# A change to a kernel

A Trainium2 kernel in raw Bass. Each change is traced through the code before it is run; then its result is given, and at the end why.

## The inputs

From the reference program:

~~~python
kernel_name = 'mk_seq_preln_d2_jaxref_r8_a732f0'
~~~

The reference program's inputs, by name, type and shape:

~~~text
L0_attn_resid_pre: float32 [2, 512, 256]
L0_attn_W_Q: float32 [16, 256, 128]
L0_attn_W_K: float32 [16, 256, 128]
L0_attn_W_V: float32 [16, 256, 128]
L0_attn_W_O: float32 [16, 128, 256]
L0_attn_b_Q: float32 [16, 128]
L0_attn_b_K: float32 [16, 128]
L0_attn_b_V: float32 [16, 128]
L0_attn_b_O: float32 [256]
L0_ffn_gate_weight: float32 [16, 256]
L0_ffn_expert_bias: float32 [16]
L0_ffn_gate_proj: float32 [16, 128, 256]
L0_ffn_up_proj: float32 [16, 128, 256]
L0_ffn_down_proj: float32 [16, 256, 128]
L0_ffn_shared_gate: float32 [128, 256]
L0_ffn_shared_up: float32 [128, 256]
L0_ffn_shared_down: float32 [256, 128]
L1_attn_q_w: float32 [256, 256]
L1_attn_k_w: float32 [256, 256]
L1_attn_v_w: float32 [256, 256]
L1_attn_q_b: float32 [256]
L1_attn_k_b: float32 [256]
L1_attn_v_b: float32 [256]
L1_attn_out_w: float32 [256, 256]
L1_attn_out_b: float32 [256]
L1_ffn_gate_w: float32 [16, 256]
L1_ffn_expert_bias: float32 [16]
L1_ffn_w_gate: float32 [16, 128, 256]
L1_ffn_w_up: float32 [16, 128, 256]
L1_ffn_w_down: float32 [16, 256, 128]
L1_ffn_sw_gate: float32 [128, 256]
L1_ffn_sw_up: float32 [128, 256]
L1_ffn_sw_down: float32 [256, 128]
~~~

## The kernel

This version passes the check below. Parts that the changes do not touch are left out, as marked.

~~~python
import itertools
from contextlib import ExitStack
import numpy as np
import concourse.bass as bass
from concourse import mybir
ALU = mybir.AluOpType
ACT = mybir.ActivationFunctionType
AX = mybir.AxisListType
F32 = mybir.dt.float32
F32R = mybir.dt.float32r
BF16 = mybir.dt.bfloat16
P = 128
B, S, D = 2, 512, 256
T = B * S
NT = T // P
QT = S // P
DC = D // P
# ... lines 18 to 22 left out
E, I = 16, 128
# ... lines 24 to 43 left out
def build_program(nc, a, out):
    es = ExitStack()
    with es:
        sems = {}
        def sem(name):
            if name not in sems:
                sems[name] = es.enter_context(nc.semaphore(name))
            return sems[name]
# ... lines 52 to 57 left out
        x = sb("x", [P, NT, D])
        ident = sb("ident", [P, P])
        xn = sb("xn", [P, NT, D])
        xT_at = cursor[0]
        xT_hi = sb("xT_hi", [P, DC, T], F32R)
        xT_lo = sb("xT_lo", [P, DC, T], F32R)
        stats = sb("stats", [P, NT, 6])
        meanvar = sb("meanvar", [P, NT, 2])
        vareps = sb("vareps", [P, NT])
        rstd = sb("rstd", [P, NT])
        minus_half = sb("minus_half", [P, NT])
# ... lines 69 to 97 left out
        ones_r = sb("ones_r", [P, S], F32R)
# ... lines 99 to 104 left out
            r.gu = sb(f"gu{f}", [P, 2, S])
            r.guw = sb(f"guw{f}", [P, 2, S])
            r.hid_at = cursor[0]
            r.hid = [sb(f"hid{f}_{p}", [P, 2, S], F32R) for p in ("hi", "lo")]
        def ffn_small(r):
            r.gw = [sb(f"gw_{p}", [P, DC, E], F32R) for p in ("hi", "lo")]
            r.score = sb("score", [P, 2, QT, E])
            r.onep = sb("onep", [P, QT, E])
            r.biased = sb("biased", [P, QT, E])
            r.pairsum = sb("pairsum", [P, QT * GROUPS, 6])
            r.gscore = sb("gscore", [P, QT, GROUPS])
            r.ggt = sb("ggt", [P, QT, GROUPS * GROUPS])
            r.geq = sb("geq", [P, QT, GROUPS * GROUPS])
            r.grank = sb("grank", [P, QT * GROUPS])
            r.gkeep = sb("gkeep", [P, QT * GROUPS])
            r.gpen = sb("gpen", [P, QT * GROUPS])
            r.masked = sb("masked", [P, QT, E])
            r.best = sb("best", [P, QT, 8])
            r.above = sb("above", [P, QT, E])
            r.nabove = sb("nabove", [P, QT])
            r.runs = sb("runs", [P, 5, QT, 2 * E])
            r.fits = sb("fits", [P, QT, E])
            r.chosen = sb("chosen", [P, QT, E])
            r.wsum = sb("wsum", [P, QT])
            r.wsume = sb("wsume", [P, QT])
            r.wrec = sb("wrec", [P, QT])
            r.cw = sb("cw", [P, 2, QT, E])
            r.cwT = sb("cwT", [E, S])
            r.sexp = sb("sexp", [E, S])
        ff = [Tiles(), Tiles()]
        small = Tiles()
        cursor[0] = region
        w1_raw = sb("w1_raw", [P, 6, DC, D])
        early1 = cursor[0]
        w1 = [sb(f"w1_{p}", [P, 5, DC, D], F32R) for p in ("hi", "lo")]
        cos1 = sb("cos1", [P, S])
        sin1 = sb("sin1", [P, S])
        b1 = sb("b1", [P, 4, DC])
        bv1 = sb("bv1", [P, D])
        rc, rs, rr = (sb(f"{name}", [P, 2, S]) for name in ("rc", "rs", "rr"))
        qk1 = [sb(f"qk1_{p}", [P, 2, DC, S], F32R) for p in ("hi", "lo")]
        early1_end = cursor[0]
        cursor[0] = early1
        ffn_large(ff[1], 1)
        assert cursor[0] <= early1_end
        cursor[0] = early1_end
        qs = sb("qs", [P, 6, S], F32R)
        ks = sb("ks", [P, 6, S], F32R)
        nm1 = sb("nm1", [P, 2, 4 * QT])
        nm_s = sb("nm_s", [P, 2, 8 * QT], F32R)
        nmT = sb("nmT", [8 * QT, 2, P], F32R)
        rd = sb("rd", [P, QT, 4])
        vx = [sb("vx_0", [P, QT, H1, 2 * DH1])]
        late = cursor[0]
        ffn_large(ff[0], 0)
        late_end = cursor[0]
        cursor[0] = ff[0].hid_at
        bv_rows = sb("bv_rows", [P, H0 * DH0])
        assert cursor[0] <= late_end and late >= l0_end
        cursor[0] = late_end
        ffn_small(small)
        assert cursor[0] <= nc.sbuf_usable_end
        cursor[0] = late
        vx.append(sb("vx_1", [P, QT, H1, 2 * DH1]))
        zst = sb("zst", [P, 2, S])
        znT = sb("znT", [P, QT, 2, 4 * DH1])
        zc = sb("zc", [P, B * DC, S])
        e1 = sb("e1", [P, 2 * QT, S])
        assert cursor[0] <= late_end
        ps = es.enter_context(nc.psum_tensor("ps", [P, 8, BANK], F32))
        cw_dram = [nc.dram_tensor(f"cw_dram{k}", (E, T), F32).ap() for k in range(2)]
        stk_dram = [nc.dram_tensor(f"stk_{t}", (N1 * P, S), F32).ap() for t in ("q", "k")]
        def known(v):
            return isinstance(v, int)
        def wait(eng, name, value):
            if not known(value) or value > 0:
                eng.wait_ge(sem(name), value)
        def valid(n, count):
            return not known(n) or 0 <= n < count
        def ln_stats(dve, k, h):
# ... lines 185 to 191 stand in the diff
            for t in tiles:
                dve.wait_ge(sem("ln_stats"), k * NT + t + 1)
                dve.bn_aggr(meanvar[:, t, :], stats[:, t, :]).then_inc(sem("ln_aggr"), 1)
            dve.wait_ge(sem("ln_aggr"), k * NT + (h + 1) * QT)
            dve.tensor_scalar(vareps[:, tiles.start:tiles.stop], meanvar[:, tiles.start:tiles.stop, 1], LN_EPS, None,
                              ALU.add).then_inc(sem("ln_var"), 1)
        def ln_xn(dve, k, h):
            dve.wait_ge(sem("ln_rstd"), 2 * k + h + 1)
            for t in range(h * QT, (h + 1) * QT):
                dve.tensor_scalar(xn[:, t, :], x[:, t, :], meanvar[:, t, 0:1], rstd[:, t:t + 1],
                                  ALU.subtract, ALU.mult).then_inc(sem("xn"), 1)
        RING_T = ((2, 0), (2, 1), (3, 0))
# ... lines 204 to 210 stand in the diff
                dve.wait_ge(sem("xT_hi"), 2 * DC * k + g + 1)
                dve.tensor_tensor(xT_lo[:, c, h * S:(h + 1) * S], ps[:, ln_bank(k, h, c), :],
                                  fp(xT_hi[:, c, h * S:(h + 1) * S]), ALU.subtract).then_inc(sem("xT_lo"), 1)
        def ln_pool(pool, k, halves=(0, 1)):
            if k == 0 and 0 in halves:
                pool.memset(minus_half[:, :], -0.5).then_inc(sem("half"), 1)
                pool.wait_ge(sem("half"), 1)
            for h in halves:
                pool.wait_ge(sem("ln_var"), 2 * k + h + 1)
                pool.tensor_tensor(rstd[:, h * QT:(h + 1) * QT], vareps[:, h * QT:(h + 1) * QT], minus_half[:, h * QT:(h + 1) * QT],
                                   ALU.pow).then_inc(sem("ln_rstd"), 1)
        def ln_pe(pe, k, halves=(0, 1)):
            if k == 0:
                pe.wait_ge(sem("ident"), 16)
            for h in halves:
                for c in range(DC):
                    pe.wait_ge(sem("xn"), k * NT + QT * (h + 1))
                    if (k, h) in RING_T:
                        bank_wait(pe, "xT", DC * (2 * k + h) + c)
                    for t in range(QT):
                        last = pe.transpose(ps[:, ln_bank(k, h, c), t * P:(t + 1) * P],
                                            xn[:, h * QT + t, c * P:(c + 1) * P], ident[:, :])
                    last.then_inc(sem("xT_ps"), 1)
        def ln_act(act, k, halves=(0, 1)):
            for half in halves:
                for c in range(DC):
                    act.wait_ge(sem("xT_ps"), 2 * DC * k + DC * half + c + 1)
                    act.activation(xT_hi[:, c, half * S:(half + 1) * S], ps[:, ln_bank(k, half, c), :], ACT.Copy).then_inc(sem("xT_hi"), 1)
        ROW = [slice(S - P * (qi + 1), S) for qi in range(QT)]
        QORDER = (3, 2, 0, 1)
        SPOT = {3: (4, 0), 2: (3, 0), 0: (3, 3 * P), 1: (2, 0)}
        TSPOT = {0: (7, 0), 1: (3, P), 3: (3, 0), 2: (4, 2 * P)}
        TGROUP = ((0,), (1, 3), (2,))
        def of_tile(n, qi):
            return QT * (n - 1) + QORDER.index(qi) + 1
        def of_pair(n, t):
            return 2 * (n - 1) + t + 1
        def of_group(n, g):
            return len(TGROUP) * (n - 1) + g + 1
        def a0_pe(pe, i):
            if valid(i + 2, N0):
                n = i + 2
                b = n // H0 if known(n) else batch[0]
                wait(pe, "wqk_lo", n + 1)
                for t in range(2):
# ... lines 256 to 261 stand in the diff
            if valid(i + 1, N0):
                n = i + 1
                wait(pe, "q_rot", 2 * n + 2)
                for qi in QORDER:
                    wait(pe, "sgn", of_tile(n, qi))
                    if qi == 1:
                        wait(pe, "v0", halves_by(i - 1))
                    bank, col = SPOT[qi]
                    pe.matmul(ps[:, bank, col:col + P * (qi + 1)], q_rot[:, par(1), 0, qi * P:(qi + 1) * P],
                              q_rot[:, par(1), 1, 0:P * (qi + 1)], start=True, stop=True).then_inc(sem("s"), 1)
            if valid(i - 1, N0):
                n = i - 1
                first = known(n) and n % H0 == 0
                wait(pe, "z_lo", n + 1)
                wait(pe, "wo_lo", n + 1)
                if first and n == 0:
                    pe.wait_ge(sem("bv_rows"), 2)
                if first and n > 0:
                    wait(pe, "o_ev", 2)
                for t in range(QT):
                    for j, (pw, pz) in enumerate(PARTS):
                        last = pe.matmul(ps[:, t // 2, t % 2 * D:(t % 2 + 1) * D], z0[pz][:, t * P:(t + 1) * P], wo[pw][:, :],
                                         start=first and t % 2 == 0 and j == 0, stop=j == 2, skip_group_check=True)
                last.then_inc(sem("o"), 1)
            if valid(i, N0):
                n = i
                wait(pe, "w", QT * n + QT)
                wait(pe, "z_lo", n)
                for g, js in enumerate(TGROUP):
                    if g:
                        wait(pe, "sgn", of_tile(min(n + 2, N0) if known(n) else n + 2, (0, 3)[g - 1]))
                    for j in js:
                        bank, col = TSPOT[j]
                        for qi in range(j, QT):
                            kc = (QT - 1 - qi + j) * P
                            last = pe.transpose(ps[:, bank, col + (qi - j) * P:col + (qi - j + 1) * P],
                                                w[:, qi, kc:kc + P], ident[:, :])
                    last.then_inc(sem("wT_ps"), 1)
            if valid(pair_head(i), N0):
# ... lines 301 to 306 stand in the diff
                    t = 2 * odd() + t2
                    for j in range(3 * DC):
                        c, (pw, px) = j // 3, PARTS[j % 3]
                        last = pe.matmul(ps[:, 2, t2 * D:(t2 + 1) * D], (xT_hi, xT_lo)[px][:, c, b * S + t * P:b * S + (t + 1) * P],
                                         wv[pw][:, slot_of(2 - odd()), c, :, :].rearrange("p k d -> p (k d)"),
                                         start=j == 0, stop=j == 3 * DC - 1)
                last.then_inc(sem("v_ps"), 1)
            if known(i) and i == N0 - 1:
                pe.wait_ge(sem("wT_ev"), 3 * i + 2)
                down(pe, 0, 0)
            if valid(i, N0):
                n = i
                wait(pe, "v0", n + 2 - odd())
                wait(pe, "wT_ev", 3 * n + 3)
                for j in range(QT):
                    last = pe.matmul(ps[:, 7, j * P:S], v0[:, slot_of(0), j, odd() * DH0:(odd() + 1) * DH0], wT[:, j, j * P:S],
                                     start=j == 0, stop=j == QT - 1, skip_group_check=True)
                last.then_inc(sem("pv"), 1)
        def a0_act(act, i):
            if valid(i + 2, N0):
                n = i + 2
                for t in range(2):
                    wait(act, "q_ps", of_pair(n + 1, t))
                    wait(act, "q_sin", of_pair(n, t))
                    act.activation(q_in[:, t, :], ps[:, 5 + t, :], ACT.Identity,
                                   bias=bqkv0[:, t, bass.ds(n, 1)]).then_inc(sem("q_ev"), 1)
            if valid(i + 3, N0):
                n = i + 3
                wait(act, "wqk_ld", 16 * (n + 1))
                wait(act, "q_ps", 2 * n)
                act.activation(wqk[0][:, :, :, :], wqk_raw[:, :, :, :], ACT.Copy).then_inc(sem("wqk_hi"), 1)
            if valid(i + 1, N0):
                n = i + 1
                for qi in QORDER:
                    wait(act, "s", of_tile(n + 1, qi))
                    if qi == 2:
                        wait(act, "s", of_tile(n + 1, 0))
                    wait(act, "ex", of_tile(n, qi))
                    bank, col = SPOT[qi]
                    src = ps[:, bank, col:col + P * (qi + 1)]
                    act.activation(sabs[:, qi, ROW[qi]], src, ACT.Abs, scale=SCALE0).then_inc(sem("sabs"), 1)
                    wait(act, "w", of_tile(n - 1, qi))
                    act.activation(sgn[:, par(1), qi, ROW[qi]], src, ACT.Sign).then_inc(sem("sgn"), 1)
            if valid(i, N0):
                n = i
                wait(act, "pv", n)
                for g, js in enumerate(TGROUP):
                    wait(act, "wT_ps", of_group(n + 1, g))
                    for j in js:
                        bank, col = TSPOT[j]
                        last = act.activation(wT[:, j, j * P:S], ps[:, bank, col:col + S - j * P], ACT.Copy)
                    last.then_inc(sem("wT_ev"), 1)
            if valid(i, N0):
                n = i
                wait(act, "wo_ld", 16 * (n + 1))
                wait(act, "o", n)
                act.activation(wo[0][:, :], wo_raw[:, :], ACT.Copy).then_inc(sem("wo_hi"), 1)
            if known(i) and i == H0:
                for k in range(2):
                    act.activation(xn[:, 2 * k:2 * k + 2, :].rearrange("p t d -> p (t d)"), ps[:, k, :], ACT.Copy).then_inc(sem("o_ev"), 1)
            if valid(i + 1, N0):
                n = i + 1
                for qi in QORDER:
                    wait(act, "nmax", of_tile(n + 1, qi))
                    wait(act, "w", of_tile(n, qi))
                    act.activation(ex[:, qi, ROW[qi]], sabs[:, qi, ROW[qi]], ACT.Exp,
                                   bias=nmax[:, qi:qi + 1]).then_inc(sem("ex"), 1)
            if valid(i, N0):
                n = i
                wait(act, "pv", n + 1)
                wait(act, "o", n)
                act.activation(z0[0][:, :], ps[:, 7, :], ACT.Copy).then_inc(sem("z_hi"), 1)
            if not known(i) or i not in (-3, -2):
                wv_high(act, i)
        def wv_high(act, i):
            if valid(i + 4, N0):
                n = i + 4
                wait(act, "wv_ld", 16 * (n + 1))
                wait(act, "v_ps", i + 2 - odd())
                act.activation(wv[0][:, slot_of(4), :, odd(), :], wv_raw[:, :, :], ACT.Copy).then_inc(sem("wv_hi"), 1)
        def v_rows(dve, i):
            if valid(pair_head(i), N0):
                n = pair_head(i)
                col = (n % H0 if known(n) else n - batch[0] * H0) * DH0
                wait(dve, "v_ps", halves_by(i))
                wait(dve, "pv", i - odd())
                if known(i) and i in (-2, 2):
                    dve.wait_ge(sem("bv_rows"), 1 if i < 0 else 2)
                dve.tensor_tensor(v0[:, slot_of(2 - odd()), 2 * odd():2 * odd() + 2, :],
                                  ps[:, 2, :].rearrange("p (t d) -> p t d", t=2),
                                  bv_rows[:, bass.ds(col, 2 * DH0)].unsqueeze(1).broadcast_to([P, 2, 2 * DH0]),
# ... lines 398 to 442 left out
        def wqk_low(pool, i):
            if valid(i + 3, N0):
                n = i + 3
                if known(i) and i == -3:
# ... lines 447 to 450 left out
        def a0_pool(pool, i):
            if known(i):
                wqk_low(pool, i)
            if known(i) and i == -3:
# ... lines 455 to 469 left out
            if not known(i):
                wqk_low(pool, i)
            if known(i) and N0 - 4 <= i <= N0 - 2:
                ew_low(pool, 0, i - (N0 - 4))
            if valid(i, N0):
                n = i
                wait(pool, "wo_hi", n + 1)
                if not known(i):
                    wait(pool, "den", QT * (n + 2))
                pool.tensor_tensor(wo[1][:, :], wo_raw[:, :], fp(wo[0][:, :]), ALU.subtract).then_inc(sem("wo_lo"), 1)
            if valid(i + 4, N0):
                n = i + 4
                wait(pool, "wv_hi", n + 1)
                if known(i) and i == -4:
# ... lines 484 to 486 left out
        def a0_sp(sp, i):
            def head(n):
                return n % H0 if known(n) else n - batch[0] * H0
# ... lines 490 to 499 left out
            if not known(i):
# ... lines 501 to 506 left out
            if valid(i + 4, N0):
# ... lines 508 to 511 left out
                if known(i):
# ... lines 513 to 546 left out
        def ones_sp(sp, t, g):
            rows = stk_dram[t].rearrange("(b h r) s -> b h r s", b=B, r=STK)
            sp.wait_ge(sem("ones"), 1)
            for h in range(B):
                sp.dma_start(rows[h, g * H1 // 2:(g + 1) * H1 // 2, ROWS_S:STK, :],
                             fp(ones_r[:, :])).then_inc(sem("ones_st"), 16)
        def a0_at_pool(pool, i):
            if i == -3:
                pool.wait_ge(sem("tab0"), 80)
            if H0 - 5 <= i < H0 - 1:
                t = 2 * (i - (H0 - 5))
                pool.wait_ge(sem("bo_row"), 1)
                pool.wait_ge(sem("xn"), NT)
# ... lines 560 to 577 left out
        def warm(pe, count, bank, src):
            for _ in range(count):
                pe.matmul(ps[:, bank, :], src[:, 0:P], src[:, 0:S], start=True, stop=True)
# ... lines 581 to 585 left out
        def bias_rows_act(act, k):
            act.wait_ge(sem("bv_ps"), k + 1)
            act.activation(bv_rows[:, 8 * k * DH0:8 * (k + 1) * DH0], ps[:, BV_BANK[k]:BV_BANK[k] + 2, :].rearrange("p b s -> p (b s)"),
                           ACT.Copy).then_inc(sem("bv_rows"), 1)
        def a0_at_pe(pe, i):
            if i == -2:
# ... lines 592 to 598 left out
                warm(pe, 7, 3, ones_r)
# ... lines 600 to 619 left out
            if i == -1:
                pe.wait_ge(sem("bo_row"), 1)
                pe.wait_ge(sem("xT_lo"), 2 * DC)
# ... lines 623 to 782 left out
        def logits(pe, f, h):
            pe.wait_ge(sem("xT_lo"), DC * (2 * (2 * f + 1) + h + 1))
# ... lines 785 to 788 left out
            for j in range(3 * DC):
                c, (pw, px) = j // 3, PARTS[j % 3]
                last = pe.matmul(ps[0:E, Y_BANK[f, h][0], :], small.gw[pw][:, c, :], half_of((xT_hi, xT_lo)[px][:, c, :], h),
# ... lines 792 to 824 left out
        def gate(pe, f, i):
            m, h = ITEMS[i]
            pe.wait_ge(sem("xT_lo"), DC * (2 * (2 * f + 1) + h + 1))
# ... lines 828 to 833 left out
            for j in range(3 * DC):
                c, (pw, px) = j // 3, PARTS[j % 3]
                last = pe.matmul(ps[:, gu_pair(f, i)[0], :], ff[f].ew[pw][:, i % EW_SLOTS, c * P:(c + 1) * P],
                                 half_of((xT_hi, xT_lo)[px][:, c, :], h), start=j == 0, stop=j == 3 * DC - 1)
            last.then_inc(sem("gate"), 1)
        def up(pe, f, i):
            m, h = ITEMS[i]
            wait_f(pe, f, "gu", gu_before(f, i))
            for j in range(3 * DC):
                c, (pw, px) = j // 3, PARTS[j % 3]
                last = pe.matmul(ps[:, gu_pair(f, i)[1], :], ff[f].ew[pw][:, i % EW_SLOTS, (DC + c) * P:(DC + c + 1) * P],
                                 half_of((xT_hi, xT_lo)[px][:, c, :], h), start=j == 0, stop=j == 3 * DC - 1)
            last.then_inc(sem("up"), 1)
        def down(pe, f, i):
# ... lines 848 to 854 left out
            for t in range(QT):
                for j, (pw, px) in enumerate(PARTS):
                    last = pe.matmul(ps[:, Y_BANK[f, h][t // 2], t % 2 * D:(t % 2 + 1) * D], ff[f].hid[px][:, i % 2, t * P:(t + 1) * P],
# ... lines 858 to 1246 left out
        DONE_BY = {"max": "max", "taken": "nmT", "zT": "znT", "zc": "zc", "qk": "rs", "v": "v1", "y": "y_add", "xT": "xT_lo",
# ... lines 1248 to 1326 left out
        def group_pe(pe, g, sw):
            t, mt, h = GROUPS1[g]
            bank_wait(pe, "qk", 2 * g + sw)
            if sw == 0:
                pe.wait_ge(sem("xT_lo"), 2 * DC * 2 + DC * (h + 1))
# ... lines 1332 to 1334 left out
            for j in range(3 * DC):
                ch, (pw, px) = j // 3, PARTS[j % 3]
                last = pe.matmul(ps[:, BANK_OF["qk", 2 * g + sw], :], w1[pw][:, 2 * t + sw, ch, mt * P:(mt + 1) * P],
                                 half_of((xT_hi, xT_lo)[px][:, ch, :], h), start=j == 0, stop=j == 3 * DC - 1)
            last.then_inc(sem("qk1_ps"), 1)
        def v_pe(pe, v):
            bank_wait(pe, "v", v)
            pe.wait_ge(sem("w1_lo"), 5)
            for t2 in range(2):
                t = 2 * v + t2
                for j in range(3 * DC):
                    ch, (pw, px) = j // 3, PARTS[j % 3]
                    last = pe.matmul(ps[:, BANK_OF["v", v], t2 * D:(t2 + 1) * D], (xT_hi, xT_lo)[px][:, ch, t * P:(t + 1) * P],
                                     w1[pw][:, 4, ch, :], start=j == 0, stop=j == 3 * DC - 1)
            last.then_inc(sem("v1_ps"), 1)
        def maximum_pe(pe, n):
# ... lines 1351 to 1355 left out
            if n in WARM_MAX:
                warm(pe, 2, BANK_OF["max", n], xT_hi[:, 0, :])
# ... lines 1358 to 1564 left out
        def x_bias(pool, h):
            pool.wait_ge(sem("xn"), 2 * NT + QT * (h + 1))
# ... lines 1567 to 1627 left out
            zt = ps[:, BANK_OF["zT", quad] if quad < QUADS - 1 else ZT_TAIL, :].rearrange("p (i j d) -> p i j d", i=QT, j=HEADS)
            dve.wait_ge(sem("zT"), quad + 1)
            dve.reciprocal(rd[:, :, :], zt[:, :, :, DH1]).then_inc(sem("rd"), 1)
            dve.wait_ge(sem("rd"), quad + 1)
            wait(dve, "zcT", quad // 2)
            dve.tensor_tensor(znT[:, :, quad % 2, :].rearrange("p i (j d) -> p i j d", j=HEADS), zt[:, :, :, 0:DH1],
                              rd[:, :, :].unsqueeze(3).broadcast_to([P, QT, HEADS, DH1]), ALU.mult).then_inc(sem("znT"), 1)
        def slot_dve(dve, k, j):
            if has_tile(k):
                maximum_dve(dve, HEADS * (k + LEAD) + j)
            if zT_at(k, j) is not None:
                normal(dve, zT_at(k, j))
            if (k, j) in STEP_GROUP:
                group_dve(dve, *STEP_GROUP[k, j])
            if (k, j) in STEP_V:
                v_dve(dve, STEP_V[k, j])
        def a1_row_dve(dve, i, part):
            if part == 0 and i == ROW_T:
                ln_xn(dve, 2, 0)
            if part == 1:
                for g, sw in ROW_GROUP.get(i, ()):
                    group_dve(dve, g, sw)
                if i in ROW_V:
                    v_dve(dve, ROW_V[i])
                if i in ROW_HIGH:
                    low(dve, ROW_HIGH[i])
                if i in W1_AT:
                    w1_low(dve, W1_AT[i])
            if i in ROW_LEAD:
                for j in (0, 1) if part == 0 else (2, 3):
                    slot_dve(dve, ROW_LEAD[i], j)
        def a1_tail_dve(dve, i):
            if i == TAIL_ZT:
                normal(dve, QUADS - 1)
            if i == TAIL_Y + 1:
                ln_stats(dve, 3, 1)
            if i == TAIL_Y:
                for k in range(2):
                    t = QT + 2 * k
                    dve.wait_ge(sem("x_bo"), B)
                    dve.wait_ge(sem("y1"), t + 2)
                    dve.tensor_tensor(x[:, t:t + 2, :], x[:, t:t + 2, :],
                                      ps[:, k, :].rearrange("p (t d) -> p t d", t=2), ALU.add).then_inc(sem("x_add"), 1)
        def a1_dve(dve):
            def y_add(t, bank):
                dve.wait_ge(sem("y1"), t + 1)
                dve.tensor_tensor(x[:, t, :], x[:, t, :], ps[:, bank, 0:D], ALU.add).then_inc(sem("y_add"), 1)
                if t % 2 == 1:
                    dve.wait_ge(sem("y_add"), t + 1)
                    dve.sem_inc(sem("x_add"), 1)
            route = ffn_route(dve, 1)
            routes[1] = route
            for s in range(STEPS):
                for j in range(HEADS):
                    slot_dve(dve, s, j)
                    if (s, j) == (0, 1):
                        ln_stats(dve, 2, 1)
                if s == STEP_T1:
                    ln_low(dve, 2, 1)
                for t in STEP_Y.get(s, ()):
                    if t == 0:
                        dve.wait_ge(sem("x_bo"), 1)
                    y_add(t, BANK_OF["y", t])
                if s == STEP_LN:
                    ln_stats(dve, 3, 0)
                    gw_high(dve, 1)
                if s == STEP_T0:
                    ln_low(dve, 3, 0)
                if STEP_LOGIT < s <= STEP_LOGIT + 2:
                    next(route)
                if s in STEP_ITEM:
                    i = STEP_ITEM[s]
                    gated(dve, 1, i)
                    if i in (1, 3):
                        hid_low(dve, 1, i // 2)
                    if i == 4:
                        hid_low(dve, 1, 2)
                        hid_low(dve, 1, 3)
                if s == STEP_LOGIT + 2:
                    next(route)
# ... lines 1708 to 1720 stand in the diff
                sp.dma_start(dst[:, :], a[name]).then_inc(sem("tab0"), 16)
            sp.dma_start(bqkv0[:, :, :], a["bqkv0"]).then_inc(sem("tab0"), 16)
            a0_steps(sp, a0_sp, a0_at_sp, -3)
            ffn_sp_run(sp, 0)
            sp.wait_ge(sem("x_add"), 8)
            a1_sp(sp)
            ffn_sp_run(sp, 1)
            for k in range(4):
                sp.wait_ge(sem("x_add"), 12 + k + 1)
                sp.dma_start(out.rearrange("(t p) d -> p t d", p=P)[:, 2 * k:2 * k + 2, :],
                             x[:, 2 * k:2 * k + 2, :]).then_inc(sem("out"), 16)
            sp.wait_ge(sem("out"), 64)
        @block.tensor
        def _(pe):
# ... lines 1735 to 1746 stand in the diff
            ffn_pe(pe, 1, LOOP_AT + 1)
        @block.scalar
        def _(act):
            a0_steps(act, a0_act, a0_at_act)
            ffn_act(act, 0, LOOP_AT)
            a1_act(act)
            ffn_act(act, 1, LOOP_AT + 1)
        @block.vector
        def _(dve):
            dve.memset(ones_r[:, :].bitcast(F32), 1.0).then_inc(sem("ones"), 1)
            ln_stats(dve, 0, 0)
            ln_xn(dve, 0, 0)
            ln_low(dve, 0, 0)
            a0_steps(dve, a0_dve, a0_at_dve)
            ffn_dve(dve, 0, routes[0], LOOP_AT)
            a1_dve(dve)
            ffn_dve(dve, 1, routes[1], LOOP_AT + 1)
        @block.gpsimd
        def _(pool):
            ln_pool(pool, 0, (0,))
            a0_steps(pool, a0_pool, a0_at_pool)
            ffn_pool(pool, 0, LOOP_AT)
            a1_pool(pool)
            ffn_pool(pool, 1, LOOP_AT + 1)
def _rope_tables():
    pos = np.arange(S, dtype=np.float32)
    inv0 = (1.0 / np.float32(10000.0) ** (np.arange(0, DH0, 2, dtype=np.float32) / np.float32(DH0))).astype(np.float32)
    f0 = (pos[None, :] * inv0[:, None]).astype(np.float32)
    cos0, sin0 = np.repeat(np.cos(f0), 2, 0), np.repeat(np.sin(f0), 2, 0)
    sin0[0::2] *= -1.0
    inv1 = (1.0 / np.float32(10000.0) ** (np.arange(0, DH1, 2, dtype=np.float32) / np.float32(DH1))).astype(np.float32)
    f1 = (pos[None, :] * inv1[:, None]).astype(np.float32)
    cos1 = np.tile(np.concatenate([np.cos(f1), np.cos(f1)]), (P // DH1, 1))
    sin1 = np.tile(np.concatenate([-np.sin(f1), np.sin(f1)]), (P // DH1, 1))
    return cos0, sin0, cos1, sin1
def _layout(i):
    def chunks(m):
        return m.reshape(-1, P, m.shape[-1]).transpose(1, 0, 2)
    i = {k: np.asarray(v) for k, v in i.items()}
    d = {"x": i["L0_attn_resid_pre"].reshape(T, D), "ident": np.eye(P, dtype=np.float32)}
    d["cos0"], d["sin0"], d["cos1"], d["sin1"] = _rope_tables()
    def heads(wt):
        return wt.reshape(H0, DC, P, DH0).transpose(0, 2, 1, 3)
    d["wqk0"] = np.stack([heads(i["L0_attn_W_Q"]), heads(i["L0_attn_W_K"])], axis=2)
    d["wv0"] = heads(i["L0_attn_W_V"])
    d["wo0"] = i["L0_attn_W_O"].reshape(H0, DH0, D)
    bias = np.stack([i["L0_attn_b_Q"], i["L0_attn_b_K"], i["L0_attn_b_V"]])
    d["bqkv0"] = np.tile(bias.transpose(2, 0, 1), (1, 1, B))
    d["bo0"] = i["L0_attn_b_O"].reshape(DC, P).T
    lower = np.arange(GROUPS)[None, :] < np.arange(GROUPS)[:, None]
    d["lower4"] = lower.astype(np.float32).reshape(-1)
    names = (("gate_weight", "expert_bias", "gate_proj", "up_proj", "down_proj", "shared_gate", "shared_up", "shared_down"),
             ("gate_w", "expert_bias", "w_gate", "w_up", "w_down", "sw_gate", "sw_up", "sw_down"))
    for f in range(2):
        gate_w, ebias, g, u, dn, sg, su, sd = (i[f"L{f}_ffn_{n}"] for n in names[f])
        d[f"gw{f}"] = chunks(gate_w.T)
        d[f"ebias{f}"] = ebias
        every = [(sg, su, sd)] + [(g[e], u[e], dn[e]) for e in range(E)]
        d[f"ew{f}"] = np.stack([np.concatenate([chunks(g_.T).reshape(P, D), chunks(u_.T).reshape(P, D), dn_.T], axis=1)
                                for g_, u_, dn_ in every])
    swap = (np.arange(D) // DH1) * DH1 + (np.arange(D) + DH1 // 2) % DH1
    q, k = i["L1_attn_q_w"], i["L1_attn_k_w"]
    d["w1"] = np.stack([chunks(m.T) for m in (q, q[swap], k, k[swap], i["L1_attn_v_w"], i["L1_attn_out_w"])], axis=1)
    qb, kb = i["L1_attn_q_b"], i["L1_attn_k_b"]
    d["b1"] = np.stack([v.reshape(DC, P).T for v in (qb, qb[swap], kb, kb[swap])], axis=1)
    d["bv1"] = i["L1_attn_v_b"]
    d["bo1"] = i["L1_attn_out_b"].reshape(DC, P).T
    return {k: np.ascontiguousarray(v) for k, v in d.items()}
def kernel(**inputs):
    import concourse.bacc as bacc
    from concourse.bass_utils import run_bass_kernel_spmd
    nc = bacc.Bacc("TRN2", target_bir_lowering=False, num_devices=1)
    arrays = {f"in_{k}": v for k, v in _layout(inputs).items()}
    aps = {k[3:]: nc.dram_tensor(k, v.shape, mybir.dt.from_np(v.dtype), kind="ExternalInput").ap() for k, v in arrays.items()}
    out = nc.dram_tensor("out", (T, D), F32, kind="ExternalOutput").ap()
    build_program(nc, aps, out)
    r = run_bass_kernel_spmd(nc, [arrays], core_ids=[0])
    return r.results[0]["out"].reshape(B, S, D)
~~~

## The check

Each version is built for the chip and then run in the instruction-level simulator with its race detector on. The run must end, and the outputs must be finite and agree with the reference within bounds. A version can fail by a data race, a semaphore race, a deadlock, NaN or inf, wrong values, a read of memory that it has not written, or a refusal by the build. The simulator fills memory that was never written with NaN and refuses most reads of bytes that still belong to an earlier tile. The race detector takes semaphore waits and drains, with what follows from them, as order. Queue order serves between TensorE's matmuls and transposes, except in the row-tile case below; on another engine it does not order a compute instruction's write after an earlier compute instruction's read, whatever the distance. It also counts as data races, when nothing orders them, two engines on one PSUM bank and 32-partition quadrant, reads included; two matmuls from different row tiles of one tiling mode into one bank and quadrant; and two Pool instructions in which different Q7 cores both read or both write the same 16 partitions, the cores being counted from each operand's start partition. A wait on an engine's compute instruction covers its earlier compute instructions. Most reads of SBUF or PSUM bytes last written under another tensor's name are refused, padding included.

## Change 1, to the kernel above

~~~diff
--- before.py
+++ after.py
@@ -185,7 +185,7 @@
             tiles = range(h * QT, (h + 1) * QT)
             for t in tiles:
                 if k == 0:
-                    dve.wait_ge(sem(f"x_ld{h}"), 16)
+                    dve.wait_ge(sem(f"x_first{t // 2}" if h == 0 else "x_ld"), 16)
                 else:
                     dve.wait_ge(sem("x_add"), 4 * (k - 1) + t // 2 + 1)
                 dve.bn_stats(stats[:, t, :], x[:, t, :]).then_inc(sem("ln_stats"), 1)
@@ -204,7 +204,7 @@
         def ln_bank(k, h, c):
             if (k, h) in RING_T:
                 return BANK_OF["xT", DC * (2 * k + h) + c]
-            return {(0, 0): 4, (0, 1): 0, (1, 0): 5, (1, 1): 0, (3, 1): 2}[k, h] + c
+            return {(0, 0): (4, 7), (0, 1): (0, 1), (1, 0): (5, 6), (1, 1): (0, 1), (3, 1): (2, 3)}[k, h][c]
         def ln_low(dve, k, h):
             for c in range(DC):
                 g = DC * h + c
@@ -256,6 +256,8 @@
                     wait(pe, "q_rot", of_pair(n, t))
                     for j in range(3 * DC):
                         c, (pw, px) = j // 3, PARTS[j % 3]
+                        if known(i) and n == 0 and t == 0 and j % 3 != 1:
+                            pe.wait_ge(sem("xT_lo" if px else "xT_hi"), c + 1)
                         last = pe.matmul(ps[:, 5 + t, :], wqk[pw][:, t, c, :], (xT_hi, xT_lo)[px][:, c, b * S:(b + 1) * S],
                                          start=j == 0, stop=j == 3 * DC - 1)
                     last.then_inc(sem("q_ps"), 1)
@@ -301,6 +303,8 @@
                 n = pair_head(i)
                 b = n // H0 if known(n) else batch[0]
                 wait(pe, "wv_lo", n + 2)
+                if known(i) and n == 0:
+                    pe.wait_ge(sem("bv_rows"), 1)
                 if valid(i + 1, N0):
                     wait(pe, "sgn", of_tile(i + 2, 1))
                 for t2 in range(2):
@@ -1708,13 +1712,12 @@
         block = es.enter_context(nc.Block())
         @block.sync
         def _(sp):
-            def x_load(h):
-                sp.dma_start(x[:, h * QT:(h + 1) * QT, :], a["x"].rearrange("(t p) d -> p t d", p=P)[:, h * QT:(h + 1) * QT, :]
-                             ).then_inc(sem(f"x_ld{h}"), 16)
-            x_load(0)
+            for k in range(2):
+                sp.dma_start(x[:, 2 * k:2 * k + 2, :], a["x"].rearrange("(t p) d -> p t d", p=P)[:, 2 * k:2 * k + 2, :]
+                             ).then_inc(sem(f"x_first{k}"), 16)
             sp.dma_start(ident[:, :], a["ident"]).then_inc(sem("ident"), 16)
             a0_sp(sp, -4)
-            x_load(1)
+            sp.dma_start(x[:, QT:NT, :], a["x"].rearrange("(t p) d -> p t d", p=P)[:, QT:NT, :]).then_inc(sem("x_ld"), 16)
             for k in range(2):
                 sp.dma_start(bo_in[:, k, :], a[f"bo{k}"]).then_inc(sem("tab0"), 16)
             for dst, name in ((cos0, "cos0"), (sin0, "sin0")):
@@ -1735,12 +1738,10 @@
             pe.wait_ge(sem("ones"), 1)
             warm(pe, 14, 7, ones_r)
             pe.wait_ge(sem("ln_rstd"), 1)
-            warm(pe, 10, 7, ones_r)
+            warm(pe, 5, 7, ones_r)
             ln_pe(pe, 0, (0,))
             pe.wait_ge(sem("tab0"), 80)
             bias_rows(pe, 0)
-            pe.wait_ge(sem("xT_lo"), DC)
-            pe.wait_ge(sem("bv_rows"), 1)
             a0_steps(pe, a0_pe, a0_at_pe)
             ffn_pe(pe, 0, LOOP_AT)
             a1_pe(pe)
~~~

### Trace

1. The diff, hunk by hunk.
 - `ln_stats`: for k = 0 the DVE waits on `x_first0` or `x_first1` (h = 0) or `x_ld` (h = 1) instead of `x_ld0` or `x_ld1`.
 - `ln_bank`: each entry becomes a pair indexed by c. Only (0,0) could change value: banks 4 and 5 become 4 and 7.
 - `a0_pe`, query part: waits on `xT_hi` or `xT_lo` are added inside the j loop for n = 0, t = 0.
 - `a0_pe`, value part: a wait `bv_rows >= 1` is added for n = 0, ahead of writes to bank 2.
 - Sync block: the first half of x is loaded by two DMAs with their own semaphores; the second half signals `x_ld`.
 - Tensor block: the second warm-up falls from 10 to 5 matmuls; two waits ahead of `a0_steps` are removed, `xT_lo >= DC` and `bv_rows >= 1`.

2. The x loads. Trip k = 0 writes `x[:, 0:2, :]` and raises `x_first0` by 16; k = 1 writes `x[:, 2:4, :]` and raises `x_first1` by 16. With h = 0, t runs 0 to 3 and t // 2 is 0, 0, 1, 1, so t = 0, 1 wait on the first and t = 2, 3 on the second. Each tile read by `bn_stats(stats[:, t, :], x[:, t, :])` lies in the DMA waited for. Could one semaphore be filled by two DMAs, so that 16 means a mixture? No: each of the three names has exactly one 16-step DMA, and the Trainium skill's DMA page says the full 16 means all data landed.

3. The second half: t = 4 to 7 wait `x_ld >= 16`, raised by the DMA into `x[:, QT:NT, :]`, that is 4:8. `ln_xn` reads x on the same DVE after these waits. The old names `x_ld0` and `x_ld1` vanish from the printed lines. A wait on them in left-out lines would hang, but no printed line holds one. The name count grows by one semaphore.

4. `ln_bank` by value. (0,1) gives 0, 1; (1,0) gives 5, 6; (1,1) gives 0, 1; (3,1) gives 2, 3. All equal the old base + c. (0,0) gives 4, then 7. All three users, `ln_pe`, `ln_act` and `ln_low`, call the same function, so writer and readers agree.

5. Who else is on bank 7 then? The 14 and 5 warm-up matmuls write `ps[:, 7, :]` on TensorE. The transposes that follow write the same bank on TensorE over all 128 rows, so queue order serves. Each warm-up has start and stop set, and the four fp32 transposes overwrite columns 0 to 511 in full, so no warm-up value remains in what is read. ScalarE reads bank 7 only after `xT_ps >= 2`, raised by the last transpose for c = 1. VectorE reads after `xT_hi >= 2`, raised by that ScalarE read. While TensorE fills bank 7, ScalarE may read bank 4: a different bank.

6. The next write to bank 7: is it behind VectorE's read? After `ln_pe` comes `bias_rows(pe, 0)`, whose body and `BV_BANK` are left out. Its evacuation reads `BV_BANK[k]:BV_BANK[k] + 2`. In the passing code it ran with no printed wait between the transposes into 4 and 5 and itself, so a pair holding 4 or 5 is unlikely. A pair 6, 7 would now collide; the value is unseen. The added `bv_rows` wait stands in front of bank 2 writes, which fits a pair containing bank 2. The printed later writers of bank 7 are the `TSPOT[0]` transposes and the `pv` matmuls, both from i = 0. By then TensorE has waited `xT_lo >= 2` (step 7), which closes them.

7. The query matmuls at i = -2: n = 0, t = 0, six values of j. For c = 0: j = 0 waits, j = 1 does not, j = 2 waits, with value 1. For c = 1: j = 3 and j = 5 wait, with value 2. Is the middle term covered? `PARTS` is left out. If its order is (0,0), (1,0), (0,1), then j = 1 reads `xT_hi` chunk 0, covered by j = 0's `xT_hi >= 1`, and j = 2 waits `xT_lo >= 1`. If the order were (0,0), (0,1), (1,0), j = 1 would read `xT_lo` unguarded, but then the printed `"xT_lo" if px` would never choose low at j % 3 of 0 or 2. The expression only has a use with the first order.

8. Values of those waits. `ln_act` raises `xT_hi` once per c, and `ln_low` raises `xT_lo` once per c, both in order on one queue, so c + 1 names chunk c. t = 1 and later heads of batch 0 follow on the same queue after `xT_lo >= 2`. The value matmuls read both chunks of `xT_hi` and `xT_lo`, and also come after.

9. Banks 5 and 6 as q destinations. `q_rot` at n = 0, t = 0 has value 2·(-1) + 0 + 1 = -1, so no wait. Formerly bank 5 held xT and the removed `xT_lo >= DC` protected it. Now bank 5 has no pending reader in the printed lines, so starting before `ln_low` is finished meets no reader of 5 or 6. Bank 4 is still read by ScalarE and VectorE; its next printed writer is the score for qi = 3 at i = -1, after `xT_lo >= 2`.

10. The removed `bv_rows` wait. It kept TensorE off the bias banks until ScalarE had read them. Before the new wait TensorE now writes banks 5 and 6 only. At i = -2, `pair_head` gives n = 0, and the new wait precedes the write to bank 2. But `a0_at_pe(-2)` has `warm(pe, 7, 3, ones_r)` into bank 3: if the bias pair is 2, 3 and that hook runs ahead of `a0_pe(-2)`, this write races with ScalarE's bias read. The body of `a0_steps` and the lines just ahead of the warm-up are left out. If the step runs first, the wait covers bank 3 too, as well as scores at i = -1 in banks 3 and 2 and transposes into 0 and 1.

11. Can the moved waits deadlock? Formerly TensorE passed `xT_lo >= 2` and `bv_rows >= 1` before any q matmul, so ScalarE and VectorE had to supply both without q. The new waits ask no more than those two implied, and later, so no new cycle arises. VectorE's `v_rows` still has its own `bv_rows` wait.

12. Weighing. All printed accesses close. The riskiest new access is xT chunk 1 in bank 7, between warm-ups and the attention writers; it is closed by TensorE's own `xT_lo` wait at c + 1 = 2. What remains open is the unseen `BV_BANK` value and the hook order, either of which would give a PSUM bank race. The placement of the new waits fits a schedule that avoids both. The forecast is a pass.

Verdict before the run: it passes the check (chance of passing: 80 in 100).

### Result

The version passed the check. It also gave the right result on a Trainium2 chip.

## Why change 1 passed

A near version failed with a data race:

~~~text
PsumBankConflict: PSUM bank conflict (core 0): PE WRITE(ps) and the earlier Activation READ(ps) both use PSUM bank 5, partitions 0-31, and nothing orders them: the earlier instruction is Activation instruction #4 and engine PE is only synchronized with Activation instructions through #3.
Prior Instruction I-6407 : ACT Activation wait:S[xT_ps]>=2 out=[dt.float32r@xT_hi_52_set+1024:[[2048, 128], [1, 512]]] in=[dt.float32@ps_set+2560:[[4096, 128], [1, 512]], 0, 1, 0] func=ActivationFunctionType.Copy  update:S[xT_hi]++1
[cut]
~~~

From that version to this one:

~~~diff
--- before.py
+++ after.py
@@ -205,5 +205,5 @@
             if (k, h) in RING_T:
                 return BANK_OF["xT", DC * (2 * k + h) + c]
-            return {(0, 0): 4, (0, 1): 0, (1, 0): 5, (1, 1): 0, (3, 1): 2}[k, h] + c
+            return {(0, 0): (4, 7), (0, 1): (0, 1), (1, 0): (5, 6), (1, 1): (0, 1), (3, 1): (2, 3)}[k, h][c]
         def ln_low(dve, k, h):
             for c in range(DC):
~~~

The easiest place to break is the first query matmul. With `pe.wait_ge(sem("xT_lo"), DC)` removed ahead of `a0_steps`, TensorE starts it after `xT_hi >= 1` (j = 0, c = 0) and writes `ps[:, 5 + t, :]`, bank 5 for t = 0. At that moment ScalarE's copy of chunk c = 1 and VectorE's `ln_low` on it may still be pending. The line that keeps this right is `{(0, 0): (4, 7), ...}[k, h][c]`: chunk 1 sits in bank 7, so no pending reader uses bank 5.

The near version had `(0, 0): 4` plus c, so chunk 1 lay in bank 5. Its message shows that: the ScalarE read waits `S[xT_ps]>=2`, reads `ps_set+2560` (2560 / 512 = bank 5), and is Activation #4, while PE is synchronized only through #3, which fits the c = 0 copy behind `xT_hi >= 1`. The PE writer's line is cut; the query matmul is likely. In the passing kernel before the change, the removed `xT_lo` wait of 2 protected bank 5.

The rule is the check's: two engines on one bank and 32-partition quadrant need an order, reads included. The Trainium skill's PSUM page says such a collision is a hardware error on trn2. Bank 7's next printed writers come after the c = 1 wait `xT_lo >= 2`.

The trace in hindsight. The forecast was right. Step 9 decided it: bank 5 has no pending reader once chunk 1 has moved. Step 5 (readers of bank 7) and step 6 (its later writers) completed the ground.

Step 6 is false in "with no printed wait between the transposes into 4 and 5 and itself": `pe.wait_ge(sem("tab0"), 80)` is printed there. It waits on loads, so that does not order ScalarE or VectorE reads.

Step 7 goes too far in "The expression only has a use with the first order": any order of `PARTS` with the low part of x first or last gives it a use, and in each the middle term reads an `xT_hi` chunk that the wait before it covers. Steps 6 and 10 rested on the unseen `BV_BANK`, `bias_rows`, `pair_head` and hook order. The pass settles that the simulator saw no race there; it does not show their values.

To carry over. When a coarse wait ahead of a loop is split into per-chunk waits, list the PSUM bank of every chunk still being read and check that the first writes after each finer wait land in other banks.
